# A change to a kernel

A Trainium2 kernel in raw Bass. Each change is traced through the code before it is run; then its result is given, and at the end why.

## The inputs

From the reference program:

~~~python
kernel_name = 'mk_xattn_ffn_d1_seqx_r4_cc21e9'
~~~

The reference program's inputs, by name, type and shape:

~~~text
x: float32 [32, 128, 1024]
ctx_4096: float32 [32, 128, 1024]
L0_xattn_Wq: float32 [128, 128]
L0_xattn_bq: float32 [128]
L0_xattn_Wk: float32 [128, 128]
L0_xattn_bk: float32 [128]
L0_xattn_Wv: float32 [128, 128]
L0_xattn_bv: float32 [128]
L0_xattn_Wo: float32 [128, 128]
L0_xattn_bo: float32 [128]
L0_ffn_gate_w: float32 [8, 1024]
L0_ffn_lora_A: float32 [8, 64, 1024]
L0_ffn_lora_B: float32 [8, 1024, 64]
~~~

## The kernel

This version passes the check below. Parts that the changes do not touch are left out, as marked.

~~~python
from contextlib import ExitStack
import numpy as np
import concourse.bass as bass
from concourse import mybir
F32 = mybir.dt.float32
F32R = mybir.dt.float32r
BF16 = mybir.dt.bfloat16
U32 = mybir.dt.uint32
ALU = mybir.AluOpType
ACT = mybir.ActivationFunctionType
AX_X = mybir.AxisListType.X
P = 128
T = 1024
BATCHES = 32
HEADS = 8
HD = P // HEADS
WINDOW = 16
PAD_LEFT = WINDOW // 2
QT = 16
KT = 32
TILES = T // QT
# ... lines 22 to 27 stand in the diff
PW = P // PAIRS
EXPERTS = 8
RANK = 64
ER = EXPERTS * RANK
FK = T // P
EK = ER // P
HALF = T // 2
ER2 = ER // 2
DW = ER + EXPERTS
D1 = ER2 + EXPERTS
EPS = 1e-5
SCALE = HD ** -0.5
MASKED = -1e30
# ... lines 41 to 43 left out
    def count(self, per, k):
        fixed = per * self.c + k
        return fixed if isinstance(self.j, int) and self.j == 0 else self.j * (2 * per) + fixed
# ... lines 47 to 54 left out
def build(nc, x, ctx, wqkvo, biases, down_w, up_w, ident_in, masks_in, consts_in, out):
    with ExitStack() as stack:
        def sb(name, shape, dt=F32):
            return stack.enter_context(nc.sbuf_tensor(name, shape, dt))
# ... lines 59 to 62 left out
        w_split = sb("w_split", [P, 2, 4 * P], F32R)
        down_split = sb("down_split", [P, 2, FK * DW], F32R)
        up_split = sb("up_split", [P, 2, EK * T], F32R)
        ident = sb("ident", [P, P])
        mask_rows = sb("mask_rows", [P, P], BF16)
        mask_cols = sb("mask_cols", [P, CW], BF16)
# ... lines 69 to 76 stand in the diff
        resid = [resid_pair[:, n * T:(n + 1) * T] for n in range(2)]
# ... lines 78 to 88 stand in the diff
        row_sum = sb("row_sum", [P, TILES])
        row_inv = sb("row_inv", [P, TILES])
        stats = sb("stats", [P, 2, 2, 6])
        moments = sb("moments", [P, 2, 2])
        var_eps = sb("var_eps", [P, 2])
        rstd = sb("rstd", [P, 2])
        shift = sb("shift", [P, 2])
        logits = sb("logits", [P, EXPERTS])
# ... lines 97 to 102 left out
        bank_a = psum("bank_a", T)
        bank_b = [psum(f"bank_b{m}", CW) for m in range(CHUNKS)]
        bank_c = psum("bank_c", T)
        small_in = sem("small_in")
        weights_in = [sem(f"weights_in{n}") for n in range(5)]
        weights_hi, weights_lo = sem("weights_hi"), sem("weights_lo")
        masks_ready, bq_ready = sem("masks_ready"), sem("bq_ready")
        pads_zero = sem("pads_zero")
        q_diag_zero, v_diag_zero = sem("q_diag_zero"), sem("v_diag_zero")
        raw_in = sem("raw_in")
        resid_in = [sem("resid_in0"), sem("resid_in1")]
        stored = [sem("stored0"), sem("stored1")]
        q_placed, v_placed = sem("q_placed"), sem("v_placed")
        q_done, k_done, v_done = sem("q_done"), sem("k_done"), sem("v_done")
        down_done, pv_done, ht_done = sem("down_done"), sem("pv_done"), sem("ht_done")
        scores_done, o_done = sem("scores_done"), sem("o_done")
        up_done, xt_done = sem("up_done"), sem("xt_done")
        q_out, k_out, v_out = sem("q_out"), sem("k_out"), sem("v_out")
        gap_exp, even_out, ht_hi = sem("gap_exp"), sem("even_out"), sem("ht_hi")
        exp_done, xt_hi = sem("exp_done"), sem("xt_hi")
        v_t_done, gate_step, h_done = sem("v_t_done"), sem("gate_step"), sem("h_done")
        attn_done, attn_hi = sem("attn_done"), sem("attn_hi")
        ln1_step, xn_done, xn_hi = sem("ln1_step"), sem("xn_done"), sem("xn_hi")
        ht_lo, max_done, shifted = sem("ht_lo"), sem("max_done"), sem("shifted")
        sum_done, inv_done, prob_t_done = sem("sum_done"), sem("inv_done"), sem("prob_t_done")
        x1_done, ln2_step, xn2_done = sem("x1_done"), sem("ln2_step"), sem("xn2_done")
        ctx_hi, result_done, xt_lo = sem("ctx_hi"), sem("result_done"), sem("xt_lo")
        attn_lo, rstd1, xn_lo = sem("attn_lo"), sem("rstd1"), sem("xn_lo")
        prob_done, rstd2, ctx_lo = sem("prob_done"), sem("rstd2"), sem("ctx_lo")
# ... lines 132 to 147 left out
                    step(*(Batch(j, first + u + d) for d in (1, 0, -1, -2)))
            for i in range(first + 2 * loops, BATCHES + 2):
                step(*(Batch(0, i + d) if 0 <= i + d < BATCHES else None for d in (1, 0, -1, -2)))
        @block.sync
        def _(sp):
# ... lines 153 to 166 stand in the diff
                    sp.dma_start(raw[:], x[ahead_row]).then_inc(raw_in, 16)
                    if ahead.c == 0:
                        constants()
                if prev:
                    if prev.c >= 2:
                        sp.wait_ge(stored[prev.parity], prev.turn(0))
# ... lines 173 to 178 stand in the diff
                    if ahead.c == 0:
                        load_piece(1)
                        load_piece(2)
                        load_piece(3)
                    if ahead.c == 1:
# ... lines 184 to 207 stand in the diff
            steps(sp, step)
            sp.wait_ge(stored[0], 16 * (BATCHES // 2))
            sp.wait_ge(stored[1], 16 * (BATCHES // 2))
        @block.tensor
        def _(pe):
            pe.wait_ge(weights_lo, 1)
# ... lines 214 to 219 left out
            def product(*operands):
                for n in range(3):
                    last = one_pass(n, *operands)
                return last
            def project_pass(n, bank, which, source):
# ... lines 225 to 353 stand in the diff
            def split_hi(n):
                _, exact, parts = pieces[n]
                act.wait_ge(weights_in[n], 16)
                nc.scalar.activation(parts[:, 0, :], exact, ACT.Copy).then_inc(weights_hi, 1)
            split_hi(0)
            act.wait_ge(small_in, 16 * 4)
            nc.scalar.activation(mask_rows[:], prob[:, 0:P], ACT.Copy).then_inc(masks_ready, 1)
# ... lines 361 to 428 stand in the diff
        @block.vector
        def _(dve):
            def split_lo(n):
                _, exact, parts = pieces[n]
                dve.wait_ge(weights_hi, n + 1)
                nc.vector.tensor_tensor(parts[:, 1, :], exact, parts[:, 0, :].bitcast(F32),
                                        ALU.subtract).then_inc(weights_lo, 1)
# ... lines 436 to 439 left out
            def layernorm_stats(which, source, semaphore, batch):
# ... lines 441 to 448 left out
                nc.vector.tensor_scalar(var_eps[:, which:which + 1], moments[:, which, 1:2], EPS, None,
                                        ALU.add).then_inc(semaphore, 1)
            def layernorm_shift(which, semaphore, batch):
                nc.vector.scalar_tensor_tensor(shift[:, which:which + 1], moments[:, which, 0:1], -1.0,
                                               rstd[:, which:which + 1], ALU.mult,
                                               ALU.mult).then_inc(semaphore, 1)
# ... lines 455 to 467 stand in the diff
                dve.wait_ge(gate_step, old.count(13, 3))
                fence(gate_step, 2)
                nc.vector.max_index(top_at[:], top[:], logits[:]).then_inc(gate_step, 1)
                dve.wait_ge(gate_step, old.count(13, 5))
                nc.vector.tensor_copy(top_atf[:], top_at[:, 0:2]).then_inc(gate_step, 1)
# ... lines 473 to 486 left out
                nc.vector.tensor_tensor(pick[:, 2, :], pick[:, 0, :], pick[:, 1, :],
                                        ALU.add).then_inc(gate_step, 1)
                dve.wait_ge(gate_step, old.count(13, 13))
            def weigh_experts(old, n):
                experts = slice(n * EXPERTS // 2, (n + 1) * EXPERTS // 2)
                dve.wait_ge(down_done, old.count(2, n + 1))
                if n == 0 and old.c >= 1:
# ... lines 494 to 505 stand in the diff
                if m >= 2 or cur.c >= 1:
                    dve.wait_ge(prob_t_done, cur.count(CHUNKS, m - 1))
                nc.vector.tensor_tensor(prob[:, m % 2 * CW:(m % 2 + 1) * CW].rearrange("p (n j) -> p n j", j=KT), scores,
                                        row_max[:, cols].unsqueeze(2).broadcast_to([P, CT, KT]),
                                        ALU.subtract).then_inc(shifted, 1)
            def weights_sum(cur, m):
                cols = slice(m * CT, (m + 1) * CT)
                dve.wait_ge(exp_done, cur.count(CHUNKS, m + 1))
                nc.vector.tensor_reduce(row_sum[:, cols],
                                        prob[:, m % 2 * CW:(m % 2 + 1) * CW].rearrange("p (n j) -> p n j", j=KT),
                                        AX_X, ALU.add).then_inc(sum_done, 1)
                dve.wait_ge(sum_done, cur.count(CHUNKS, m + 1))
                if m == 0 and cur.c >= 1:
                    dve.wait_ge(prob_done, cur.count(CHUNKS, 0))
# ... lines 520 to 527 stand in the diff
                y = resid[old.parity][:, n * HALF:(n + 1) * HALF]
                dve.wait_ge(up_done, old.count(2, n + 1))
# ... lines 530 to 552 stand in the diff
                    nc.vector.tensor_scalar(raw[:], raw[:], rstd[:, 0:1], shift[:, 0:1], ALU.mult,
# ... lines 554 to 586 stand in the diff
                    for n in range(2):
                        half = slice(n * HALF, (n + 1) * HALF)
                        dve.wait_ge(o_done, prev.count(2, n + 1))
                        nc.vector.scalar_tensor_tensor(x1[:, half], bank_c[:, half], bias[:, 3:4],
                                                       x1[:, half], ALU.add,
                                                       ALU.add).then_inc(x1_done, 1)
# ... lines 593 to 634 stand in the diff
            for padded in (k_sb, v_sb):
                nc.gpsimd.memset(padded[:, 0:PAD_LEFT], 0.0).then_inc(pads_zero, 1)
                nc.gpsimd.memset(padded[:, PAD_LEFT + T:KPAD], 0.0).then_inc(pads_zero, 1)
            nc.gpsimd.memset(q_diag[:], 0.0).then_inc(q_diag_zero, 1)
            pool.wait_ge(small_in, 16 * 4)
            def weights_norm(cur, m):
                cols = slice(m * CT, (m + 1) * CT)
                pool.wait_ge(inv_done, cur.count(CHUNKS, m + 1))
                p3 = prob[:, m % 2 * CW:(m % 2 + 1) * CW].rearrange("p (n j) -> p n j", j=KT)
                nc.gpsimd.tensor_tensor(p3, p3, row_inv[:, cols].unsqueeze(2).broadcast_to([P, CT, KT]),
                                        ALU.mult).then_inc(prob_done, 1)
            def step(ahead, cur, prev, old):
                if ahead:
                    pool.wait_ge(ln1_step, ahead.count(6, 5))
                    nc.gpsimd.tensor_tensor(rstd[:, 0:1], var_eps[:, 0:1], consts[:, 2:3],
                                            ALU.pow).then_inc(rstd1, 1)
# ... lines 651 to 668 stand in the diff
                                            ALU.subtract).then_inc(ctx_lo, 1)
                    if ahead.c == 0:
                        pool.wait_ge(weights_lo, 4)
# ... lines 672 to 677 stand in the diff
    rows = np.arange(P)
    mask_rows = (rows[:, None] == rows[None, :] % QT).astype(np.float32)
    key = np.arange(CW) % KT
    inside = (key[None, :] >= rows[:, None]) & (key[None, :] < rows[:, None] + WINDOW)
    mask_cols = np.where(inside | (rows[:, None] >= QT), 0.0, MASKED).astype(np.float32)
    consts = np.zeros((P, 4 + EXPERTS), np.float32)
# ... lines 684 to 688 left out
    return np.eye(P, dtype=np.float32), np.concatenate([mask_rows, mask_cols], axis=1), consts
def kernel(**inputs):
# ... lines 691 to 698 left out
    down = a["L0_ffn_lora_A"].reshape(ER, T)
    down = np.concatenate([down[:ER2], a["L0_ffn_gate_w"], down[ER2:]], axis=0)
    down = down.T.reshape(FK, P, DW).transpose(1, 0, 2).reshape(P, FK * DW)
    up = a["L0_ffn_lora_B"].transpose(0, 2, 1).reshape(EK, P, T).transpose(1, 0, 2).reshape(P, EK * T)
    ident, masks, consts = shape_constants()
# ... lines 704 to 715 left out
~~~

## The check

Each version is built for the chip and then run in the instruction-level simulator with its race detector on. The run must end, and the outputs must be finite and agree with the reference within bounds. A version can fail by a data race, a semaphore race, a deadlock, NaN or inf, wrong values, a read of memory that it has not written, or a refusal by the build. The simulator fills memory that was never written with NaN and refuses most reads of bytes that still belong to an earlier tile. The race detector takes semaphore waits and drains, with what follows from them, as order. Queue order serves between TensorE's matmuls and transposes, except in the row-tile case below; on another engine it does not order a compute instruction's write after an earlier compute instruction's read, whatever the distance. It also counts as data races, when nothing orders them, two engines on one PSUM bank and 32-partition quadrant, reads included; two matmuls from different row tiles of one tiling mode into one bank and quadrant; and two Pool instructions in which different Q7 cores both read or both write the same 16 partitions, the cores being counted from each operand's start partition. A wait on an engine's compute instruction covers its earlier compute instructions. Most reads of SBUF or PSUM bytes last written under another tensor's name are refused, padding included.

## Change 1, to the kernel above

~~~diff
--- before.py
+++ after.py
@@ -22,6 +22,7 @@
 CHUNKS = 4
 CT = TILES // CHUNKS
 CW = CT * KT
+HT = TILES // 2
 GROUPS = 4
 KPAD = T + 2 * PAD_LEFT
 PAIRS = 4
@@ -69,8 +70,8 @@
         bias = sb("bias", [P, 4])
         bq_scaled = sb("bq_scaled", [P, 1])
         consts = sb("consts", [P, 4 + EXPERTS])
-        q_diag = sb("q_diag", [P, HEADS * T])
-        v_diag = sb("v_diag", [P, PAIRS // 2 * PW * TILES])
+        q_diag = sb("q_diag", [P, HEADS * QT * HT])
+        v_diag = sb("v_diag", [P, PAIRS * PW * HT])
         raw = sb("raw", [P, T])
         src_split = sb("src_split", [P, 2, T], F32R)
         resid_pair = sb("resid_pair", [P, 2 * T])
@@ -78,11 +79,13 @@
         q_sb = sb("q_sb", [P, T])
         k_sb = sb("k_sb", [P, KPAD])
         v_sb = sb("v_sb", [P, KPAD])
-        v_t = sb("v_t", [P, PW * TILES])
+        v_t = sb("v_t", [P, 2, PW * HT])
         prob = sb("prob", [P, 2 * CW])
         prob_t = sb("prob_t", [P, TILES * KT])
         attn = sb("attn", [P, T])
-        mid_split = sb("mid_split", [P, 2, T], F32R)
+        xn2 = sb("xn2", [P, T])
+        attn_split = sb("attn_split", [P, 2, T], F32R)
+        xt_split = sb("xt_split", [P, 2, T], F32R)
         h_sb = sb("h_sb", [P, ER])
         ht_split = sb("ht_split", [P, 2, ER], F32R)
         row_max = sb("row_max", [P, TILES])
@@ -153,14 +156,31 @@
             def load_piece(n):
                 source, buffer, _ = pieces[n]
                 sp.dma_start(buffer, source).then_inc(weights_in[n], 16)
+            def place_q(half):
+                w = QT * HT
+                for h in range(HEADS):
+                    rows = slice(HD * h, HD * (h + 1))
+                    sp.dma_start(q_diag[rows, h * w:(h + 1) * w],
+                                 q_sb[rows, half * w:(half + 1) * w]).then_inc(q_placed, 16)
+            def place_v(half):
+                w = PW * HT
+                for g in range(PAIRS):
+                    rows = slice(PW * g, PW * (g + 1))
+                    sp.dma_start(v_diag[rows, g * w:(g + 1) * w],
+                                 v_t[rows, half, :]).then_inc(v_placed, 16)
             def constants():
                 load_piece(0)
                 sp.dma_start(consts[:], consts_in).then_inc(small_in, 16)
                 sp.dma_start(bias[:], biases).then_inc(small_in, 16)
                 sp.dma_start(prob[:, 0:P + CW], masks_in).then_inc(small_in, 16)
                 sp.dma_start(ident[:], ident_in).then_inc(small_in, 16)
+            def snap(count):
+                return count if isinstance(count, int) else sp.snap(count)
             def step(ahead, cur, prev, old):
                 ahead_row, prev_row, old_row = (b and b.row(sp) for b in (ahead, prev, old))
+                if cur:
+                    pv_before, pv_half = (snap(cur.count(CHUNKS, n)) for n in (0, 2))
+                    v_half, v_whole = (snap(cur.count(2, n)) for n in (1, 2))
                 if ahead:
                     if ahead.c >= 1:
                         sp.wait_ge(ctx_lo, ahead.count(1, 0))
@@ -173,6 +193,9 @@
                     if prev.c <= 1:
                         sp.wait_ge(weights_lo, 5)
                     sp.dma_start(resid[prev.parity], x[prev_row]).then_inc(resid_in[prev.parity], 16)
+                if cur:
+                    sp.wait_ge(scores_done, cur.count(CHUNKS, 2))
+                    place_q(1)
                 if ahead:
                     sp.wait_ge(xn_lo, ahead.count(1, 1))
                     sp.dma_start(raw[:], ctx[ahead_row]).then_inc(raw_in, 16)
@@ -184,24 +207,23 @@
                         sp.wait_ge(weights_lo, 3)
                         load_piece(4)
                 if cur:
+                    sp.wait_ge(v_t_done, v_half)
                     if cur.c >= 1:
-                        sp.wait_ge(pv_done, cur.count(CHUNKS, 0))
+                        sp.wait_ge(pv_done, pv_before)
                     else:
                         sp.wait_ge(v_diag_zero, 1)
-                    sp.wait_ge(v_t_done, cur.count(1, 1))
-                    for g in range(PAIRS):
-                        at = g % 2 * PW * TILES
-                        sp.dma_start(v_diag[PW * g:PW * (g + 1), at:at + PW * TILES],
-                                     v_t[PW * g:PW * (g + 1), :]).then_inc(v_placed, 16)
+                    place_v(0)
                 if ahead:
                     if ahead.c >= 1:
                         sp.wait_ge(scores_done, ahead.count(CHUNKS, 0))
                     else:
                         sp.wait_ge(q_diag_zero, 1)
                     sp.wait_ge(q_out, ahead.count(1, 1))
-                    for h in range(HEADS):
-                        sp.dma_start(q_diag[HD * h:HD * (h + 1), h * T:(h + 1) * T],
-                                     q_sb[HD * h:HD * (h + 1), :]).then_inc(q_placed, 16)
+                    place_q(0)
+                if cur:
+                    sp.wait_ge(v_t_done, v_whole)
+                    sp.wait_ge(pv_done, pv_half)
+                    place_v(1)
                 if old:
                     sp.wait_ge(result_done, old.count(2, 2))
                     sp.dma_start(out[old_row], resid[old.parity]).then_inc(stored[old.parity], 16)
@@ -225,129 +247,148 @@
                 half = slice(n // 3 * HALF, (n // 3 + 1) * HALF)
                 return one_pass(n % 3, bank[:, half], w_split, slice(which * P, (which + 1) * P),
                                 source, half, True, True)
+            def tiles(m, s):
+                return [(t, m % 2 * CT + t) for t in range(s * CT // GROUPS, (s + 1) * CT // GROUPS)]
+            def open_scores(cur, m):
+                if m >= 2 or cur.c >= 1:
+                    pe.wait_ge(shifted, cur.count(CHUNKS, m - 1))
+                nc.tensor.matmul(bank_b[m % 2][:], mask_rows[:], mask_cols[:],
+                                 start=True, stop=False, skip_group_check=True)
+            def scores_group(m, s):
+                for t, n in tiles(m, s):
+                    at = (m * CT + t) * QT
+                    last = nc.tensor.matmul(bank_b[m % 2][:, t * KT:(t + 1) * KT],
+                                            q_diag[:, n:n + (P - 1) * HT + 1:HT],
+                                            k_sb[:, at:at + KT],
+                                            start=False, stop=t == CT - 1, skip_group_check=True)
+                if s == GROUPS - 1:
+                    last.then_inc(scores_done, 1)
+            def weighted_group(m, s):
+                for t, n in tiles(m, s):
+                    at = (m * CT + t) * KT
+                    last = nc.tensor.matmul(bank_b[2 + m % 2][:, t * PW:(t + 1) * PW],
+                                            v_diag[:, n:n + (P - 1) * HT + 1:HT],
+                                            prob_t[:, at:at + KT], start=True, stop=True)
+                if s == GROUPS - 1:
+                    last.then_inc(pv_done, 1)
+            def transposes(bank, source, blocks):
+                for f in blocks:
+                    last = nc.tensor.transpose(bank[:, f * P:(f + 1) * P],
+                                               source[:, f * P:(f + 1) * P], ident[:])
+                return last
+            def down(n, f):
+                lo, hi = ((0, D1), (D1, DW))[n]
+                last = product(bank_a[:, n * HALF:n * HALF + hi - lo], xt_split,
+                               slice(f * P, (f + 1) * P), down_split,
+                               slice(f * DW + lo, f * DW + hi), f == 0, f == FK - 1)
+                if f == FK - 1:
+                    last.then_inc(down_done, 1)
+            def up(n, e):
+                last = product(bank_a[:, n * HALF:(n + 1) * HALF], ht_split,
+                               slice(e * P, (e + 1) * P), up_split,
+                               slice(e * T + n * HALF, e * T + (n + 1) * HALF),
+                               e == 0, e == EK - 1)
+                if e == EK - 1:
+                    last.then_inc(up_done, 1)
             def step(ahead, cur, prev, old):
-                if cur:
-                    pe.wait_ge(ctx_hi, cur.count(1, 1))
-                    pe.wait_ge(ctx_lo, cur.count(1, 1))
-                    if cur.c >= 2:
-                        pe.wait_ge(x1_done, cur.count(2, -2))
-                    pe.wait_ge(q_out, cur.count(1, 1))
-                    for n in range(6):
-                        last = project_pass(n, bank_c, 2, src_split)
-                    last.then_inc(v_done, 1)
-                    for n in range(6):
-                        if n % 3 == 0 and cur.c >= 3:
-                            pe.wait_ge(result_done, cur.count(2, n // 3 - 5))
-                        last = project_pass(n, bank_a, 1, src_split)
-                    last.then_inc(k_done, 1)
+                if old:
+                    pe.wait_ge(xn2_done, old.count(1, 1))
+                    if old.c >= 1:
+                        pe.wait_ge(result_done, old.count(2, 0))
+                    transposes(bank_a, xn2, range(0, 4)).then_inc(xt_done, 1)
+                    transposes(bank_a, xn2, range(4, FK)).then_inc(xt_done, 1)
+                if cur:
+                    pe.wait_ge(k_out, cur.count(1, 1))
+                    for n in range(3):
+                        project_pass(n, bank_c, 2, src_split)
+                    pe.wait_ge(q_placed, cur.count(32 * HEADS, 16 * HEADS))
+                    for m in range(2):
+                        open_scores(cur, m)
+                        for s in range(GROUPS):
+                            scores_group(m, s)
+                            if m == 0 and s < 3:
+                                last = project_pass(3 + s, bank_c, 2, src_split)
+                                if s == 2:
+                                    last.then_inc(v_done, 1)
+                if prev:
+                    pe.wait_ge(v_placed, prev.count(32 * PAIRS, 32 * PAIRS))
                 if old:
                     pe.wait_ge(xt_hi, old.count(2, 2))
                     pe.wait_ge(xt_lo, old.count(2, 2))
-                    if prev:
-                        pe.wait_ge(shifted, prev.count(CHUNKS, CHUNKS))
-                if prev:
-                    pe.wait_ge(v_placed, prev.count(16 * PAIRS, 16 * PAIRS))
-                for m in range(CHUNKS):
+                    if old.c == 0:
+                        pe.wait_ge(weights_lo, 5)
+                for m in range(2, CHUNKS):
                     if prev:
                         pe.wait_ge(prob_t_done, prev.count(CHUNKS, m + 1))
-                        if m >= 2:
-                            pe.wait_ge(attn_done, prev.count(CHUNKS, m - 1))
-                        elif prev.c >= 1:
-                            pe.wait_ge(xt_lo, prev.count(2, m - 1))
+                        pe.wait_ge(attn_done, prev.count(CHUNKS, m - 1))
                     for s in range(GROUPS):
+                        if prev:
+                            weighted_group(m, s)
                         if old:
-                            if m == s == old.c == 0:
-                                pe.wait_ge(weights_lo, 5)
-                            n, f = divmod(m * GROUPS + s, FK)
-                            lo, hi = ((0, D1), (D1, DW))[n]
-                            last = product(bank_b[2 + n][:, 0:hi - lo], mid_split,
-                                           slice(f * P, (f + 1) * P), down_split,
-                                           slice(f * DW + lo, f * DW + hi), f == 0, f == FK - 1)
-                            if f == FK - 1:
-                                last.then_inc(down_done, 1)
-                        if prev:
-                            for t in range(s * CT // GROUPS, (s + 1) * CT // GROUPS):
-                                n = m * CT + t
-                                for rows in (slice(0, P // 2), slice(P // 2, P)):
-                                    last = nc.tensor.matmul(
-                                        bank_b[m % 2][rows, t * PW:(t + 1) * PW],
-                                        v_diag[rows, n:n + (P // 2 - 1) * TILES + 1:TILES],
-                                        prob_t[rows, n * KT:(n + 1) * KT], start=True, stop=True)
-                            if s == GROUPS - 1:
-                                last.then_inc(pv_done, 1)
-                if ahead:
-                    pe.wait_ge(xn_hi, ahead.count(1, 1))
-                    pe.wait_ge(xn_lo, ahead.count(1, 1))
-                    if cur:
-                        pe.wait_ge(v_out, cur.count(1, 1))
-                if cur:
-                    pe.wait_ge(q_placed, cur.count(16 * HEADS, 16 * HEADS))
-                    pe.wait_ge(k_out, cur.count(1, 1))
-                for m in range(CHUNKS):
-                    if m == 1 and old:
-                        pe.wait_ge(h_done, old.count(2, 2))
-                        if cur:
-                            pe.wait_ge(k_out, cur.count(1, 1))
-                        else:
-                            pe.wait_ge(result_done, old.count(2, 0))
-                        for e in range(EK):
-                            last = nc.tensor.transpose(bank_a[:, e * P:(e + 1) * P],
-                                                       h_sb[:, e * P:(e + 1) * P], ident[:])
-                        last.then_inc(ht_done, 1)
-                    if m == 1 and prev:
-                        pe.wait_ge(attn_hi, prev.count(1, 1))
-                        pe.wait_ge(attn_lo, prev.count(1, 1))
-                    if m == 2 and old:
-                        pe.wait_ge(ht_hi, old.count(1, 1))
-                        pe.wait_ge(ht_lo, old.count(1, 1))
-                    if cur:
-                        if m >= 2 and old:
-                            pe.wait_ge(h_done, old.count(2, m - 1))
-                        if m < 2 and cur.c >= 1:
-                            pe.wait_ge(attn_done, cur.count(CHUNKS, m - 1))
-                        nc.tensor.matmul(bank_b[m][:], mask_rows[:], mask_cols[:],
-                                         start=True, stop=False, skip_group_check=True)
-                    for s in range(GROUPS):
-                        if cur:
-                            for t in range(s * CT // GROUPS, (s + 1) * CT // GROUPS):
-                                n = m * CT + t
-                                last = nc.tensor.matmul(
-                                    bank_b[m][:, t * KT:(t + 1) * KT],
-                                    q_diag[:, n:n + (P - 1) * TILES + 1:TILES],
-                                    k_sb[:, n * QT:n * QT + KT],
-                                    start=False, stop=t == CT - 1, skip_group_check=True)
-                            if s == GROUPS - 1:
-                                last.then_inc(scores_done, 1)
-                        if m == 3 and s == 1 and prev:
-                            pe.wait_ge(xn2_done, prev.count(1, 1))
-                            if cur:
-                                pe.wait_ge(shifted, cur.count(CHUNKS, 2))
-                            for f in range(FK):
-                                last = nc.tensor.transpose(bank_b[f // 4][:, f % 4 * P:(f % 4 + 1) * P],
-                                                           attn[:, f * P:(f + 1) * P], ident[:])
-                                if f % 4 == 3:
-                                    last.then_inc(xt_done, 1)
-                        passes = ((0, 1), (2,), (3, 4), (5,))[s]
-                        if m == 0 and ahead:
-                            for n in passes:
+                            down(0, (m - 2) * GROUPS + s)
+                        if m == 3 and ahead:
+                            if s == 0:
+                                pe.wait_ge(xn_hi, ahead.count(1, 1))
+                                pe.wait_ge(xn_lo, ahead.count(1, 1))
+                                if cur:
+                                    pe.wait_ge(v_out, cur.count(1, 1))
+                            for n in ((0, 1), (2,), (3, 4), (5,))[s]:
                                 last = project_pass(n, bank_c, 0, src_split)
                             if s == GROUPS - 1:
                                 last.then_inc(q_done, 1)
-                        if m == 1 and prev:
-                            if s == 0 and ahead:
-                                pe.wait_ge(q_out, ahead.count(1, 1))
-                            for n in passes:
-                                last = project_pass(n, bank_c, 3, mid_split)
+                if cur:
+                    pe.wait_ge(q_placed, cur.count(32 * HEADS, 32 * HEADS))
+                for m in range(2, CHUNKS):
+                    if cur:
+                        open_scores(cur, m)
+                    for s in range(GROUPS):
+                        if cur:
+                            scores_group(m, s)
+                        if m == 2 and old:
+                            down(1, 2 * s)
+                            down(1, 2 * s + 1)
+                        if m == 3 and prev:
+                            if s == 0:
+                                pe.wait_ge(attn_hi, prev.count(1, 1))
+                                pe.wait_ge(attn_lo, prev.count(1, 1))
+                                if ahead:
+                                    pe.wait_ge(q_out, ahead.count(1, 1))
+                                elif cur:
+                                    pe.wait_ge(v_out, cur.count(1, 1))
+                            for n in ((0, 1), (2,), (3, 4), (5,))[s]:
+                                last = project_pass(n, bank_c, 3, attn_split)
                                 if n % 3 == 2:
                                     last.then_inc(o_done, 1)
-                        if m >= 2 and old:
-                            n, e = m - 2, s
-                            last = product(bank_a[:, n * HALF:(n + 1) * HALF], ht_split,
-                                           slice(e * P, (e + 1) * P), up_split,
-                                           slice(e * T + n * HALF, e * T + (n + 1) * HALF),
-                                           e == 0, e == EK - 1)
-                            if e == EK - 1:
-                                last.then_inc(up_done, 1)
+                        if m == 3 and s == 2 and old:
+                            pe.wait_ge(h_done, old.count(2, 2))
+                            transposes(bank_a, h_sb, range(EK)).then_inc(ht_done, 1)
+                if cur:
+                    pe.wait_ge(v_placed, cur.count(32 * PAIRS, 16 * PAIRS))
+                if old:
+                    pe.wait_ge(ht_hi, old.count(1, 1))
+                    pe.wait_ge(ht_lo, old.count(1, 1))
+                for m in range(2):
+                    if cur:
+                        pe.wait_ge(prob_t_done, cur.count(CHUNKS, m + 1))
+                        if cur.c >= 1:
+                            pe.wait_ge(attn_done, cur.count(CHUNKS, m - 1))
+                    for s in range(GROUPS):
+                        if cur:
+                            weighted_group(m, s)
+                        if old:
+                            up(m, s)
+                        if m == 1 and s < 3 and ahead:
+                            if s == 0:
+                                pe.wait_ge(ctx_hi, ahead.count(1, 1))
+                                pe.wait_ge(ctx_lo, ahead.count(1, 1))
+                                if prev:
+                                    pe.wait_ge(x1_done, prev.count(2, 2))
+                                else:
+                                    pe.wait_ge(q_out, ahead.count(1, 1))
+                            project_pass(2 * s, bank_c, 1, src_split)
+                            last = project_pass(2 * s + 1, bank_c, 1, src_split)
+                            if s == 2:
+                                last.then_inc(k_done, 1)
             steps(pe, step)
         @block.scalar
         def _(act):
@@ -361,68 +402,73 @@
             nc.scalar.activation(mask_cols[:], prob[:, P:P + CW], ACT.Copy).then_inc(masks_ready, 1)
             nc.scalar.activation(bq_scaled[:], bias[:, 0:1], ACT.Copy, scale=SCALE).then_inc(bq_ready, 1)
             act.wait_ge(pads_zero, 4)
-            def even_heads(prev, m):
-                act.wait_ge(pv_done, prev.count(CHUNKS, m + 1))
-                if m == 0 and prev.c >= 1:
-                    act.wait_ge(xt_done, prev.count(2, 0))
-                src = bank_b[m % 2][:].rearrange("p (n h i) -> p n h i", h=2, i=QT)
+            def even_heads(b, m):
+                act.wait_ge(pv_done, b.count(CHUNKS, m + 1))
+                if m == 0 and b.c >= 1:
+                    act.wait_ge(attn_lo, b.count(1, 0))
+                src = bank_b[2 + m % 2][:].rearrange("p (n h i) -> p n h i", h=2, i=QT)
                 dst = attn[:, m * CT * QT:(m + 1) * CT * QT]
                 nc.scalar.activation(dst.rearrange("p (n i) -> p n i", i=QT), src[:, :, 0, :],
                                      ACT.Copy, scale=consts[:, 0:1]).then_inc(even_out, 1)
             def exponentials(cur, m):
                 act.wait_ge(shifted, cur.count(CHUNKS, m + 1))
-                nc.scalar.activation(prob[:, m % 2 * CW:(m % 2 + 1) * CW], prob[:, m % 2 * CW:(m % 2 + 1) * CW], ACT.Exp).then_inc(exp_done, 1)
+                half = slice(m % 2 * CW, (m % 2 + 1) * CW)
+                nc.scalar.activation(prob[:, half], prob[:, half], ACT.Exp).then_inc(exp_done, 1)
             def step(ahead, cur, prev, old):
+                if old:
+                    for n in range(2):
+                        act.wait_ge(xt_done, old.count(2, n + 1))
+                        if n == 0 and old.c >= 1:
+                            act.wait_ge(down_done, old.count(2, 0))
+                        half = slice(n * HALF, (n + 1) * HALF)
+                        nc.scalar.activation(xt_split[:, 0, half], bank_a[:, half],
+                                             ACT.Copy).then_inc(xt_hi, 1)
                 if cur:
                     act.wait_ge(v_done, cur.count(1, 1))
                     if cur.c >= 1:
-                        act.wait_ge(v_t_done, cur.count(1, 0))
+                        act.wait_ge(v_t_done, cur.count(2, 0))
                     nc.scalar.activation(v_sb[:, PAD_LEFT:PAD_LEFT + T], bank_c[:], ACT.Identity,
                                          bias=bias[:, 2:3]).then_inc(v_out, 1)
-                    act.wait_ge(k_done, cur.count(1, 1))
-                    if cur.c >= 1:
-                        act.wait_ge(scores_done, cur.count(CHUNKS, 0))
-                    nc.scalar.activation(k_sb[:, PAD_LEFT:PAD_LEFT + T], bank_a[:], ACT.Identity,
-                                         bias=bias[:, 1:2]).then_inc(k_out, 1)
                     if cur.c == 0:
                         split_hi(1)
                         split_hi(2)
                         split_hi(3)
-                if prev:
-                    even_heads(prev, 0)
-                    even_heads(prev, 1)
+                    exponentials(cur, 0)
+                    exponentials(cur, 1)
+                if prev:
+                    even_heads(prev, 2)
+                if ahead:
+                    act.wait_ge(q_done, ahead.count(1, 1))
+                    if ahead.c >= 1:
+                        act.wait_ge(q_placed, ahead.count(32 * HEADS, 0))
+                    else:
+                        act.wait_ge(bq_ready, 1)
+                    nc.scalar.activation(q_sb[:].rearrange("p (h i n) -> p h n i", h=2, n=HT),
+                                         bank_c[:].rearrange("p (h n i) -> p h n i", h=2, i=QT),
+                                         ACT.Identity, bias=bq_scaled[:], scale=SCALE).then_inc(q_out, 1)
+                if prev:
+                    even_heads(prev, 3)
                 if old:
                     act.wait_ge(gate_step, old.count(13, 7))
                     nc.scalar.activation(gate[:, 1:2], gate[:, 0:1], ACT.Exp).then_inc(gap_exp, 1)
-                if prev:
-                    even_heads(prev, 2)
-                    even_heads(prev, 3)
-                if ahead:
-                    act.wait_ge(q_done, ahead.count(1, 1))
-                    if ahead.c >= 1:
-                        act.wait_ge(q_placed, ahead.count(16 * HEADS, 0))
-                    else:
-                        act.wait_ge(bq_ready, 1)
-                    nc.scalar.activation(q_sb[:].rearrange("p (i n) -> p n i", n=TILES),
-                                         bank_c[:].rearrange("p (n i) -> p n i", i=QT), ACT.Identity,
-                                         bias=bq_scaled[:], scale=SCALE).then_inc(q_out, 1)
-                if cur:
-                    exponentials(cur, 0)
+                if cur:
+                    exponentials(cur, 2)
                 if old:
                     act.wait_ge(ht_done, old.count(1, 1))
                     if old.c >= 1:
                         act.wait_ge(up_done, old.count(2, 0))
                     nc.scalar.activation(ht_split[:, 0, :], bank_a[:, 0:ER], ACT.Copy).then_inc(ht_hi, 1)
                 if cur:
-                    exponentials(cur, 1)
-                    exponentials(cur, 2)
-                if prev:
-                    for n in range(2):
-                        act.wait_ge(xt_done, prev.count(2, n + 1))
-                        nc.scalar.activation(mid_split[:, 0, n * HALF:(n + 1) * HALF], bank_b[n][:],
-                                             ACT.Copy).then_inc(xt_hi, 1)
-                if cur:
                     exponentials(cur, 3)
+                    even_heads(cur, 0)
+                if ahead:
+                    act.wait_ge(k_done, ahead.count(1, 1))
+                    if ahead.c >= 1:
+                        act.wait_ge(scores_done, ahead.count(CHUNKS, 0))
+                    nc.scalar.activation(k_sb[:, PAD_LEFT:PAD_LEFT + T], bank_c[:], ACT.Identity,
+                                         bias=bias[:, 1:2]).then_inc(k_out, 1)
+                if cur:
+                    even_heads(cur, 1)
                     if cur.c == 0:
                         split_hi(4)
             steps(act, step)
@@ -455,13 +501,13 @@
                 dve.wait_ge(semaphore, batch.count(6, 6))
             def join_heads(prev, m):
                 dve.wait_ge(even_out, prev.count(CHUNKS, m + 1))
-                src = bank_b[m % 2][:].rearrange("p (n h i) -> p n h i", h=2, i=QT)
+                src = bank_b[2 + m % 2][:].rearrange("p (n h i) -> p n h i", h=2, i=QT)
                 dst = attn[:, m * CT * QT:(m + 1) * CT * QT].rearrange("p (n i) -> p n i", i=QT)
                 nc.vector.scalar_tensor_tensor(dst, src[:, :, 1, :], consts[:, 1:2], dst,
                                                ALU.mult, ALU.add).then_inc(attn_done, 1)
             def choose_experts(old):
                 dve.wait_ge(down_done, old.count(2, 1))
-                nc.vector.tensor_copy(logits[:], bank_b[2][:, ER2:D1]).then_inc(gate_step, 1)
+                nc.vector.tensor_copy(logits[:], bank_a[:, ER2:D1]).then_inc(gate_step, 1)
                 dve.wait_ge(gate_step, old.count(13, 1))
                 fence(gate_step, 2)
                 nc.vector.max(top[:], logits[:]).then_inc(gate_step, 1)
@@ -494,12 +540,12 @@
                     dve.wait_ge(ht_done, old.count(1, 0))
                 nc.vector.tensor_tensor(
                     h_sb[:, n * ER2:(n + 1) * ER2].rearrange("p (e r) -> p e r", r=RANK),
-                    bank_b[2 + n][:, 0:ER2].rearrange("p (e r) -> p e r", r=RANK),
+                    bank_a[:, n * HALF:n * HALF + ER2].rearrange("p (e r) -> p e r", r=RANK),
                     pick[:, 2, experts].unsqueeze(2).broadcast_to([P, EXPERTS // 2, RANK]),
                     ALU.mult).then_inc(h_done, 1)
             def scores_shift(cur, m):
                 cols = slice(m * CT, (m + 1) * CT)
-                scores = bank_b[m][:].rearrange("p (n j) -> p n j", j=KT)
+                scores = bank_b[m % 2][:].rearrange("p (n j) -> p n j", j=KT)
                 dve.wait_ge(scores_done, cur.count(CHUNKS, m + 1))
                 nc.vector.tensor_reduce(row_max[:, cols], scores, AX_X, ALU.max).then_inc(max_done, 1)
                 dve.wait_ge(max_done, cur.count(CHUNKS, m + 1))
@@ -520,8 +566,8 @@
                 nc.vector.reciprocal(row_inv[:, cols], row_sum[:, cols]).then_inc(inv_done, 1)
             def weights_transpose(cur, m):
                 dve.wait_ge(prob_done, cur.count(CHUNKS, m + 1))
-                if m == 0 and cur.c >= 1:
-                    dve.wait_ge(pv_done, cur.count(CHUNKS, 0))
+                if cur.c >= 1:
+                    dve.wait_ge(pv_done, cur.count(CHUNKS, m - 3))
                 nc.vector.transpose(prob_t[:, m * CW:(m + 1) * CW],
                                     prob[:, m % 2 * CW:(m % 2 + 1) * CW]).then_inc(prob_t_done, 1)
             def add_mixture(old, n):
@@ -530,23 +576,18 @@
                 nc.vector.tensor_tensor(y, bank_a[:, n * HALF:(n + 1) * HALF], y,
                                         ALU.add).then_inc(result_done, 1)
             def step(ahead, cur, prev, old):
-                if cur:
-                    dve.wait_ge(v_out, cur.count(1, 1))
-                    if cur.c >= 1:
-                        dve.wait_ge(v_placed, cur.count(16 * PAIRS, 0))
-                    windows = bass.AP(tensor=v_sb[:].tensor, offset=0,
-                                      ap=[[KPAD, P], [QT, TILES], [1, KT]])
-                    nc.vector.transpose(v_t[:].rearrange("p (c n) -> p n c", n=TILES),
-                                        windows).then_inc(v_t_done, 1)
-                    if cur.c == 0:
-                        split_lo(1)
-                        split_lo(2)
-                        split_lo(3)
+                if old:
+                    for n in range(2):
+                        half = slice(n * HALF, (n + 1) * HALF)
+                        dve.wait_ge(xt_hi, old.count(2, n + 1))
+                        nc.vector.tensor_tensor(xt_split[:, 1, half], bank_a[:, half],
+                                                xt_split[:, 0, half].bitcast(F32),
+                                                ALU.subtract).then_inc(xt_lo, 1)
                 if ahead:
                     dve.wait_ge(raw_in, ahead.count(32, 16))
                     layernorm_stats(0, raw, ln1_step, ahead)
-                if prev:
-                    join_heads(prev, 0)
+                if cur:
+                    scores_shift(cur, 0)
                 if ahead:
                     dve.wait_ge(rstd1, ahead.count(1, 1))
                     layernorm_shift(0, ln1_step, ahead)
@@ -554,33 +595,55 @@
                                             ALU.add).then_inc(xn_done, 1)
                     dve.wait_ge(xn_done, ahead.count(1, 1))
                     if cur:
-                        dve.wait_ge(k_done, cur.count(1, 1))
+                        dve.wait_ge(v_done, cur.count(1, 1))
                     nc.vector.tensor_copy(src_split[:, 0, :], raw[:]).then_inc(xn_hi, 1)
-                if prev:
-                    join_heads(prev, 1)
+                if cur:
+                    for h in range(2):
+                        dve.wait_ge(v_out, cur.count(1, 1))
+                        if cur.c >= 1:
+                            dve.wait_ge(v_placed, cur.count(32 * PAIRS, 16 * PAIRS * (h - 1)))
+                        windows = bass.AP(tensor=v_sb[:].tensor, offset=h * HT * QT,
+                                          ap=[[KPAD, P], [QT, HT], [1, KT]])
+                        nc.vector.transpose(v_t[:, h, :].rearrange("p (c n) -> p n c", n=HT),
+                                            windows).then_inc(v_t_done, 1)
+                    if cur.c == 0:
+                        split_lo(1)
+                        split_lo(2)
+                        split_lo(3)
+                    weights_sum(cur, 0)
+                    scores_shift(cur, 1)
+                if prev:
+                    join_heads(prev, 2)
+                if cur:
+                    weights_transpose(cur, 0)
+                    weights_sum(cur, 1)
+                if prev:
+                    join_heads(prev, 3)
+                    dve.wait_ge(attn_done, prev.count(CHUNKS, CHUNKS))
+                    if prev.c >= 1:
+                        dve.wait_ge(o_done, prev.count(2, 0))
+                    nc.vector.tensor_copy(attn_split[:, 0, :], attn[:]).then_inc(attn_hi, 1)
                 if old:
                     choose_experts(old)
                     weigh_experts(old, 0)
-                if prev:
-                    join_heads(prev, 2)
-                    join_heads(prev, 3)
+                if cur:
+                    weights_transpose(cur, 1)
+                if ahead:
+                    dve.wait_ge(raw_in, ahead.count(32, 32))
+                    dve.wait_ge(q_done, ahead.count(1, 1))
+                    nc.vector.tensor_copy(src_split[:, 0, :], raw[:]).then_inc(ctx_hi, 1)
                 if old:
                     weigh_experts(old, 1)
-                if prev:
-                    dve.wait_ge(attn_done, prev.count(CHUNKS, CHUNKS))
-                    if old:
-                        dve.wait_ge(down_done, old.count(2, 2))
-                    nc.vector.tensor_copy(mid_split[:, 0, :], attn[:]).then_inc(attn_hi, 1)
-                if cur:
-                    scores_shift(cur, 0)
+                if cur:
+                    scores_shift(cur, 2)
+                    weights_sum(cur, 2)
                 if old:
                     dve.wait_ge(ht_hi, old.count(1, 1))
                     nc.vector.tensor_tensor(ht_split[:, 1, :], bank_a[:, 0:ER],
                                             ht_split[:, 0, :].bitcast(F32),
                                             ALU.subtract).then_inc(ht_lo, 1)
                 if cur:
-                    weights_sum(cur, 0)
-                    scores_shift(cur, 1)
+                    scores_shift(cur, 3)
                 if prev:
                     x1 = resid[prev.parity]
                     dve.wait_ge(resid_in[prev.parity], prev.turn(1))
@@ -593,42 +656,25 @@
                     dve.wait_ge(x1_done, prev.count(2, 2))
                     layernorm_stats(1, x1, ln2_step, prev)
                 if cur:
-                    weights_transpose(cur, 0)
+                    weights_transpose(cur, 2)
+                    weights_sum(cur, 3)
+                    join_heads(cur, 0)
                 if prev:
                     dve.wait_ge(rstd2, prev.count(1, 1))
                     layernorm_shift(1, ln2_step, prev)
-                    dve.wait_ge(attn_lo, prev.count(1, 1))
-                    nc.vector.tensor_scalar(attn[:], x1[:], rstd[:, 1:2], shift[:, 1:2], ALU.mult,
+                    if prev.c >= 1:
+                        dve.wait_ge(xt_done, prev.count(2, 0))
+                    nc.vector.tensor_scalar(xn2[:], x1[:], rstd[:, 1:2], shift[:, 1:2], ALU.mult,
                                             ALU.add).then_inc(xn2_done, 1)
-                if cur:
-                    weights_sum(cur, 1)
-                if ahead:
-                    dve.wait_ge(raw_in, ahead.count(32, 32))
-                    dve.wait_ge(q_done, ahead.count(1, 1))
-                    nc.vector.tensor_copy(src_split[:, 0, :], raw[:]).then_inc(ctx_hi, 1)
-                if cur:
-                    weights_transpose(cur, 1)
-                    scores_shift(cur, 2)
-                    weights_sum(cur, 2)
-                if prev:
-                    for n in range(2):
-                        half = slice(n * HALF, (n + 1) * HALF)
-                        dve.wait_ge(xt_hi, prev.count(2, n + 1))
-                        nc.vector.tensor_tensor(mid_split[:, 1, half], bank_b[n][:],
-                                                mid_split[:, 0, half].bitcast(F32),
-                                                ALU.subtract).then_inc(xt_lo, 1)
                 if old:
                     add_mixture(old, 0)
                 if cur:
-                    scores_shift(cur, 3)
+                    weights_transpose(cur, 3)
+                    join_heads(cur, 1)
                 if old:
                     add_mixture(old, 1)
-                if cur:
-                    weights_sum(cur, 3)
-                    weights_transpose(cur, 2)
-                    weights_transpose(cur, 3)
-                    if cur.c == 0:
-                        split_lo(4)
+                if cur and cur.c == 0:
+                    split_lo(4)
             steps(dve, step)
         @block.gpsimd
         def _(pool):
@@ -651,18 +697,13 @@
                     pool.wait_ge(xn_hi, ahead.count(1, 1))
                     nc.gpsimd.tensor_tensor(src_split[:, 1, :], raw[:], src_split[:, 0, :].bitcast(F32),
                                             ALU.subtract).then_inc(xn_lo, 1)
+                if cur:
+                    weights_norm(cur, 0)
+                    weights_norm(cur, 1)
                 if prev:
                     pool.wait_ge(attn_hi, prev.count(1, 1))
-                    nc.gpsimd.tensor_tensor(mid_split[:, 1, :], attn[:], mid_split[:, 0, :].bitcast(F32),
+                    nc.gpsimd.tensor_tensor(attn_split[:, 1, :], attn[:], attn_split[:, 0, :].bitcast(F32),
                                             ALU.subtract).then_inc(attn_lo, 1)
-                if cur:
-                    weights_norm(cur, 0)
-                if prev:
-                    pool.wait_ge(ln2_step, prev.count(6, 5))
-                    nc.gpsimd.tensor_tensor(rstd[:, 1:2], var_eps[:, 1:2], consts[:, 2:3],
-                                            ALU.pow).then_inc(rstd2, 1)
-                if cur:
-                    weights_norm(cur, 1)
                 if ahead:
                     pool.wait_ge(ctx_hi, ahead.count(1, 1))
                     nc.gpsimd.tensor_tensor(src_split[:, 1, :], raw[:], src_split[:, 0, :].bitcast(F32),
@@ -672,6 +713,11 @@
                         nc.gpsimd.memset(v_diag[:], 0.0).then_inc(v_diag_zero, 1)
                 if cur:
                     weights_norm(cur, 2)
+                if prev:
+                    pool.wait_ge(ln2_step, prev.count(6, 5))
+                    nc.gpsimd.tensor_tensor(rstd[:, 1:2], var_eps[:, 1:2], consts[:, 2:3],
+                                            ALU.pow).then_inc(rstd2, 1)
+                if cur:
                     weights_norm(cur, 3)
             steps(pool, step)
 def shape_constants():
~~~

### Trace

1. The diff, hunk by hunk.
 - Constants and buffers: HT = 32. `q_diag` becomes 8*16*32 = 4096 columns (it was 8192); `v_diag` stays 4096 but full-width block diagonal; `v_t` is split into two halves. `xn2`, `attn_split` and `xt_split` replace `mid_split`.
 - sync: `place_q(half)` and `place_v(half)` raise `q_placed` by 128 and `v_placed` by 64 per half; `snap` is added; the waits on `scores_done`, `v_t_done` and `pv_done` change.
 - tensor: scores go to `bank_b[0..1]`, weighted sums to `bank_b[2..3]`, K, V, Q and O to `bank_c`, transposes, down and up to `bank_a`. K moves to the end of the `ahead` step.
 - scalar: new order. `split_hi(1..3)` follows `v_out` of batch 0; `k_out` belongs to `ahead`.
 - vector: new order. `split_lo(1..3)` moves behind the `ahead` layernorm; bank indices change.
 - gpsimd: the order of `weights_norm`, `rstd2` and `attn_lo` changes. The `ahead.c == 0` block is context.

2. Space. `q_diag` gives back 4096*4 = 16 KiB per partition. `xn2` adds 4 KiB, and the two split pairs add 16 KiB against the removed 8 KiB. The net change is -4 KiB, so space closes.

3. Shapes of the weighted product. `v_diag[:, n:n + (P - 1) * HT + 1:HT]` takes 128 columns; for n = 31 the last is 31 + 127*32 = 4095, inside 4096. `place_v` puts block g at g*1024, so column (32g + c)*32 + n holds channel c of group g. The rhs is 128 by 32 and the output is 32 columns at t*32, up to 512: one bank. Each such matmul is a complete group, so the bits that its start clears on the bank do no harm, since no sum in the bank is open. `q_diag` columns run likewise to 31 + 127*32 = 4095. All closes.

4. Does a bank or operand get reused too early at the start? `open_scores` at c = 0 waits from m = 2 on `shifted` >= 1, the chunk that held `bank_b[0]`; at c = 1, m = 0 it waits for 4 - 1 = 3, batch 0's chunk 2, the last user of that bank. V of batch 0 enters `bank_c` after `pe.wait_ge(k_out, cur.count(1, 1))`. Both close.

5. `q_placed` counts. In the step with only ahead = 0, sync waits for `q_diag_zero` and `q_out`, and `place_q(0)` brings 8*16 = 128. The tensor queue in step 0 waits for `cur.count(256, 128)` = 128. `place_q(1)` in step 0 waits for `scores_done` >= 2, which chunks 0 and 1 supply without needing it. Closes.

6. Now the weight splits at the start-up. The offsets (1, 0, -1, -2) make batch 0 `ahead` in step -1 and `cur` only in step 0. Which queue needs `weights_lo` early? Pool, in step -1: after `ctx_lo` of batch 0 stands `if ahead.c == 0:` with `pool.wait_ge(weights_lo, 4)`, then the memset of `v_diag`. Pool waits there, so none of its step 0 instructions issue until the count is 4.

7. Who raises `weights_lo` to 4? `split_lo(n)` adds one each, for n = 0 to 4. `split_lo(1)`, `split_lo(2)` and `split_lo(3)` are in the vector queue's step 0 under `cur.c == 0`, and `split_lo(4)` is at that step's end. The call of `split_lo(0)` falls in left-out lines; tensor's opening `pe.wait_ge(weights_lo, 1)` fits it. Before the three, the count is therefore 1.

8. Walk vector's step 0 with ahead = 1, cur = 0, prev and old empty.
 - `dve.wait_ge(raw_in, ahead.count(32, 16))` needs 48. Sync in step 0 waits for `ctx_lo` >= 1, which pool supplied before its wait, and loads `raw`. This passes.
 - `layernorm_stats(0, ...)` raises `ln1_step` for batch 1 and passes.
 - `scores_shift(cur, 0)` needs `scores_done` >= 1; tensor gets there by step 5, once `k_out` of batch 0 is up. That came from ACT in step -1 after `k_done`, whose operands `ctx_hi` and `ctx_lo` of batch 0 precede pool's wait. This passes.
 - `dve.wait_ge(rstd1, ahead.count(1, 1))` needs 2.

9. Who gives the second `rstd1`? Pool, at the head of its step: `pool.wait_ge(ln1_step, ahead.count(6, 5))`, then the ALU.pow with `.then_inc(rstd1, 1)`. For batch 1 that is pool's step 0, behind the `weights_lo` >= 4 wait of step -1. Vector's `split_lo(1..3)` stand below the `rstd1` wait, after `xn_hi` and the two `v_t` transposes. Hence pool waits for vector's splits and vector waits for pool's `rstd1`.

10. Can another path break the cycle? ACT can run `split_hi(1..3)` in step 0 after `v_out`, but these raise `weights_hi`, not `weights_lo`. Sync loads pieces 1 to 3 in step -1, which only feeds `weights_in`. Pool is a single in-order stream here, and each engine's own instruction stream blocks at its wait; the Trainium skill's overview gives every engine its own program counter with semaphores as the only link. Nothing else raises either semaphore. In the removed order, the v transpose and `split_lo(1..3)` stood at the top of vector's step 0, ahead of the layernorm of batch 1, so pool was released first; that is what the move lost.

11. Do races come earlier? Up to the stall, `prob` is written only after `scores_done`, and the V passes 3 to 5 write `bank_c` while the scores use `bank_b`; ACT reads `bank_c` after `v_done`. `src_split` is not rewritten before `v_done`, and vector does not reach that write anyway. Where pieces 1 to 4 are staged is in left-out lines, so a clash with the earlier K output of batch 0 cannot be judged.

12. Later places, briefly. The steady-state waits of `attn`, `xt_split` and `bank_a` have visible guards (`attn_lo`, `down_done`, `result_done`), but execution does not reach them.

13. Weighing. The cycle in step 9 is met on every schedule, in the first step in which batch 0 is `cur`: vector stays at `rstd1` >= 2 and pool at `weights_lo` >= 4, with tensor then held at `xn_hi` of batch 1. No earlier fault was found in the printed lines. The forecast is a deadlock.

Verdict before the run: it deadlocks (chance of passing: 3 in 100).

### Result

The version deadlocked.

~~~text
DeadlockException: Deadlock detected!
simulate(): machine quiescent with 20 timeline(s) still parked — deadlock:
  core 0 I-2101: parked on SemWait { wait: SyncWait { sync_type: semaphore, id: 148, ant_name: Some("shifted"), wait_mode: sem_ge_imm, wait_value: Some(2), wait_reg: None }, receive_overhead_ns: 8 }
  core 0 I-2406: parked on SemWait { wait: SyncWait { sync_type: semaphore, id: 159, ant_name: Some("rstd1"), wait_mode: sem_ge_imm, wait_value: Some(2), wait_reg: None }, receive_overhead_ns: 7 }
  core 0 I-3371: parked on SemWait { wait: SyncWait { sync_type: semaphore, id: 107, ant_name: Some("weights_lo"), wait_mode: sem_ge_imm, wait_value: Some(4), wait_reg: None }, receive_overhead_ns: 35 }
[cut]
~~~

## Trying a fix

Step 9 found this cycle. In the cut message, I-2406 is vector at `rstd1` >= 2, I-3371 pool at `weights_lo` >= 4, and I-2101, `shifted` >= 2, ACT's `exponentials(cur, 1)`, already past `split_hi(3)`. Repair: vector's three splits must precede its `rstd1` wait.

~~~diff
--- before.py
+++ after.py
@@ -584,4 +584,8 @@
                                                 xt_split[:, 0, half].bitcast(F32),
                                                 ALU.subtract).then_inc(xt_lo, 1)
+                if cur and cur.c == 0:
+                    split_lo(1)
+                    split_lo(2)
+                    split_lo(3)
                 if ahead:
                     dve.wait_ge(raw_in, ahead.count(32, 16))
@@ -607,8 +611,4 @@
                         nc.vector.transpose(v_t[:, h, :].rearrange("p (c n) -> p n c", n=HT),
                                             windows).then_inc(v_t_done, 1)
-                    if cur.c == 0:
-                        split_lo(1)
-                        split_lo(2)
-                        split_lo(3)
                     weights_sum(cur, 0)
                     scores_shift(cur, 1)
~~~

The splits need only `weights_hi` up to 4, which ACT gives after `v_out` of batch 0 without help from vector's step 0. Then `weights_lo` reaches 4, pool clears `v_diag` and supplies `rstd1` = 2. No count or space total changes. The later waits, traced through three steps, are met in order. The remaining risk is a race or staging clash in left-out lines that the stall hid; a pass is likely. Chance of passing: 82 in 100.

The patched version passed the check.

The pass confirms the cause and the cure: the cycle is gone, and no race or staging clash in left-out lines showed. The patched version was not run on a chip. In step 0, vector now waits for ACT's `weights_hi` and does the three splits before the layernorm statistics of batch 1 and `scores_shift(cur, 0)`. Splits placed just above the `rstd1` wait would cut the cycle too (not run).

## Why change 1 failed

The kernel before the change had the three splits at the top of vector's step, ahead of the layernorm of batch 1, so Pool was released first. The deciding rule comes from the code, with the Trainium skill's overview: each engine runs its own instruction stream and meets others only through semaphores. A chip would hang too (not run).

The trace in hindsight. Step 9 decided it, on the counts of steps 6 to 8, and the runs bear it out. Step 11 is false in "`prob` is written only after `scores_done`": `constants()` earlier loads `masks_in` into `prob[:, 0:P + CW]`. That does not touch the finding. Step 7's count of 1 rests on left-out lines, as it says, and the results agree with it, though the message shows only that `weights_lo` was below 4. On the staging doubt in step 11, the patched version leaves the loads of the pieces and the K output of batch 0 where change 1 put them, and its run reported no such clash.

To carry over. When a change moves an increment later in an engine's queue, as with the weight splits here, find the waits on it in the other engines' queues, start-up waits included, and check that nothing now ahead of the increment needs, directly or through a third engine, what those queues issue after their waits.
